# A change to a kernel

A Trainium2 kernel in raw Bass. Each change is traced through the code before it is run; then its result is given, and at the end why.

## The inputs

From the reference program:

~~~python
kernel_name = 'mk_prb_d1_jaxref_r8_0dc7c0'
_drawn_inputs = setup_inputs
def setup_inputs(seed: int=0):
    np.random.seed(seed)
    _w = jnp.asarray
    def _L0_attn_setup():
        import jax, jax.numpy as jnp
        import numpy as np
        HEADS = 16
        DIM_HEAD = 64
        RMS_EPS = 1e-12
        key = jax.random.key(seed)
        k1, k2, k3 = jax.random.split(key, 3)
        b, n, dim = (2, 256, 128)
        dim_inner = HEADS * DIM_HEAD
        x = jax.random.normal(k1, (b, n, dim), dtype=jnp.float32)
        gamma = jnp.ones((dim,), dtype=jnp.float32)
        w_qkv = jax.random.normal(k2, (dim, 3 * dim_inner), dtype=jnp.float32) * dim ** (-0.5)
        w_out = jax.random.normal(k3, (dim_inner, dim), dtype=jnp.float32) * dim_inner ** (-0.5)
        return {'x': x, 'gamma': gamma, 'w_qkv': w_qkv, 'w_out': w_out}
    _L0_attn_in = _L0_attn_setup()
    def _L0_ffn_setup():
        import jax, jax.numpy as jnp
        import numpy as np
        B, S, D, F, E = (2, 256, 128, 512, 8)
        LN_EPS = 1e-05
        def _layer_norm(x, gamma, beta):
            mu = jnp.mean(x, axis=-1, keepdims=True)
            var = jnp.mean(jnp.square(x - mu), axis=-1, keepdims=True)
            return (x - mu) * jax.lax.rsqrt(var + LN_EPS) * gamma + beta
        key = jax.random.key(seed)
        ks = jax.random.split(key, 8)
        def xavier(k, shape):
            fan_in, fan_out = (shape[-1], shape[-2])
            a = jnp.sqrt(6.0 / (fan_in + fan_out))
            return jax.random.uniform(k, shape, jnp.float32, -a, a)
        return {'tgt': jax.random.normal(ks[0], (B, S, D), jnp.float32), 'Wr': xavier(ks[1], (E, D)), 'br': jnp.zeros((E,), jnp.float32), 'W1': xavier(ks[2], (E, F, D)), 'b1': jnp.zeros((E, F), jnp.float32), 'W2': xavier(ks[3], (E, D, F)), 'b2': jnp.zeros((E, D), jnp.float32), 'gamma': jnp.ones((D,), jnp.float32), 'beta': jnp.zeros((D,), jnp.float32)}
    _L0_ffn_in = _L0_ffn_setup()
    _d = {'L0_attn_x': _L0_attn_in['x'], 'L0_attn_gamma': _L0_attn_in['gamma'], 'L0_attn_w_qkv': _L0_attn_in['w_qkv'], 'L0_attn_w_out': _L0_attn_in['w_out'], 'L0_ffn_Wr': _L0_ffn_in['Wr'], 'L0_ffn_br': _L0_ffn_in['br'], 'L0_ffn_W1': _L0_ffn_in['W1'], 'L0_ffn_b1': _L0_ffn_in['b1'], 'L0_ffn_W2': _L0_ffn_in['W2'], 'L0_ffn_b2': _L0_ffn_in['b2'], 'L0_ffn_gamma': _L0_ffn_in['gamma'], 'L0_ffn_beta': _L0_ffn_in['beta']}
    _x0 = _d['L0_attn_x']
    _d['L0_attn_x'] = jax.random.normal(jax.random.fold_in(jax.random.key(seed), 1), (4, 1024, 128), dtype=_x0.dtype)
    del _x0
    return _d
def setup_inputs(seed=0):
    import zlib
    import numpy as np
    out = dict(_drawn_inputs(seed))
    spreads = {'L0_attn_gamma': (1.0, 0.2),
     'L0_ffn_br': (0.0, 0.1),
     'L0_ffn_b1': (0.0, 0.1),
     'L0_ffn_b2': (0.0, 0.1),
     'L0_ffn_gamma': (1.0, 0.2),
     'L0_ffn_beta': (0.0, 0.1)}
    factors = {}
    for name, (base, spread) in spreads.items():
        noise = np.random.default_rng([zlib.crc32(name.encode()), seed]).standard_normal(out[name].shape)
        drawn = base * np.exp(spread * noise) if base else spread * noise
        out[name] = jnp.asarray(drawn.astype(out[name].dtype))
    for name, factor in factors.items():
        out[name] = (out[name] * factor).astype(out[name].dtype)
    return out
~~~

## The kernel

This version passes the check below. Parts that the changes do not touch are left out, as marked.

~~~python
from contextlib import ExitStack
import concourse.bass as bass
from concourse import mybir
ALU = mybir.AluOpType
ACT = mybir.ActivationFunctionType
AX_X = mybir.AxisListType.X
F32 = mybir.dt.float32
F32R = mybir.dt.float32r
BF16 = mybir.dt.bfloat16
I32 = mybir.dt.int32
U32 = mybir.dt.uint32
P = 128
BANK = 512
LN_EPS = 1e-5
RMS_EPS = 1e-12
TINY = 1e-30
MASKED = -1e30
def attention_and_experts(nc, x, attn_gamma, w_qkv, w_out, w_router, b_router,
                          w1, b1, w2, b2, ffn_gamma, ffn_beta, out):
    BATCH, SEQ, D = x.shape
    EXPERTS, FF, _ = w1.shape
    HEAD = 64
    HEADS = w_out.shape[0] // HEAD
    PAIRS = HEADS // 2
    TILES = SEQ // P
    ALL_TILES = BATCH * TILES
    HALVES = SEQ // BANK
    GROUP = BANK // P
    GROUPS = ALL_TILES // GROUP
    FT = FF // P
    SCALE = float(HEAD) ** -0.5
# ... lines 32 to 34 left out
    with ExitStack() as whole:
        def sb(ctx, name, shape, dt=F32):
            return ctx.enter_context(nc.sbuf_tensor(name, shape, dt))
        def ps(ctx, name, shape, dt=F32):
            return ctx.enter_context(nc.psum_tensor(name, shape, dt))
        def sem(name):
            return whole.enter_context(nc.semaphore(name))
# ... lines 42 to 45 left out
        ident = sb(whole, "ident", [P, P])
# ... lines 47 to 50 left out
        REGIONS = 2
        RT = ALL_TILES // REGIONS
        REGION = 2 * RT + EXPERTS - 1
        SORTED = REGIONS * REGION
        sorted_x = nc.dram_tensor("sorted_x", [SORTED * P, D], F32).ap()
        sorted_y = nc.dram_tensor("sorted_y", [SORTED * P, D], F32).ap()
        x_loaded = [sem(f"x_loaded{i}") for i in range(BATCH)]
        w1_loaded = [sem(f"w1_loaded{i}") for i in range(2)]
        w2_loaded = sem("w2_loaded")
# ... lines 60 to 64 left out
        nrm_ready = sem("nrm_ready")
        turned = sem("turned")
        act_read = sem("act_read")
        bank_free = [sem(f"bank_free{i}") for i in range(4)]
        logits_done = sem("logits_done")
        exp_asked = sem("exp_asked")
        exp_done = sem("exp_done")
        chosen_ready = sem("chosen_ready")
        counted = sem("counted")
        slots_ready = sem("slots_ready")
        scattered = [sem(f"scattered{i}") for i in range(REGIONS)]
        rows_loaded = [sem(f"rows_loaded{i}") for i in range(4)]
        rows_turned = sem("rows_turned")
        rows_hi = sem("rows_hi")
        rows_split = sem("rows_split")
        hidden_done = sem("hidden_done")
        hidden_copied = sem("hidden_copied")
        hidden_turned = sem("hidden_turned")
        relu_done = sem("relu_done")
        expert_out = sem("expert_out")
        expert_copied = sem("expert_copied")
        expert_stored = [sem(f"expert_stored{i}") for i in range(4)]
        waited = sem("waited")
        def rsqrt_guess(dve, v, y, t):
            yield dve.tensor_scalar(t.bitcast(I32), v.bitcast(I32), 1, None, ALU.logical_shift_right)
            yield dve.tensor_scalar(y.bitcast(I32), t.bitcast(I32), -1.0, float(0x5F3759DF), ALU.mult, ALU.add)
        def newton(dve, v, y, t):
            yield dve.tensor_tensor(t, y, y, ALU.mult)
            yield dve.scalar_tensor_tensor(out=t, in0=t, scalar=-0.5, in1=v, op0=ALU.mult, op1=ALU.mult)
            yield dve.scalar_tensor_tensor(out=y, in0=t, scalar=1.5, in1=y, op0=ALU.add, op1=ALU.mult)
        with ExitStack() as ph1:
            xn = sb(ph1, "xn", [P, ALL_TILES, D])
            nrm = sb(ph1, "nrm", [P, 2, TILES, D])
            w1_raw = sb(ph1, "w1_raw", [P, EXPERTS * FT, D])
            w2_raw = sb(ph1, "w2_raw", [P, EXPERTS, FF])
            w1T_hi = sb(ph1, "w1T_hi", [P, EXPERTS, FF], F32R)
            w1T_lo = sb(ph1, "w1T_lo", [P, EXPERTS, FF], F32R)
            w2T = sb(ph1, "w2T", [P, EXPERTS, FT, D])
            zeros = sb(ph1, "zeros", [P, SORTED * P // 13])
            wr_raw = sb(ph1, "wr_raw", [EXPERTS, D])
            b1_raw = sb(ph1, "b1_raw", [EXPERTS * FT, P])
# ... lines 106 to 112 left out
            before = sb(ph1, "before", [P, EXPERTS, EXPERTS])
# ... lines 114 to 138 left out
            ends = sb(ph1, "ends", [P, EXPERTS])
            small = sb(ph1, "small", [P, EXPERTS, EXPERTS])
            slot = sb(ph1, "slot", [P, RT, EXPERTS])
            past = sb(ph1, "past", [P, REGION, EXPERTS])
            expert_f = sb(ph1, "expert_f", [P, REGION])
            tile_expert = sb(ph1, "tile_expert", [P, SORTED], I32)
            rows = sb(ph1, "rows", [P, 4, D])
            rowsT_hi = sb(ph1, "rowsT_hi", [P, 2, P], F32R)
            rowsT_lo = sb(ph1, "rowsT_lo", [P, 2, P], F32R)
            hidden = w1_raw[:, 0:2 * FT].rearrange("p (i f) d -> p i (f d)", i=2)
            hiddenT = w1_raw[:, 2 * FT:4 * FT].rearrange("p (i f) d -> p i f d", i=2)
            result = sb(ph1, "result", [P, 4, D])
            bank = [ps(ph1, f"bank{i}", [P, BANK]) for i in range(4)]
            obank = [ps(ph1, f"obank{i}", [P, D]) for i in range(2)]
            lbank = ps(ph1, "lbank", [P, RT, EXPERTS])
            tbank = ps(ph1, "tbank", [P, BANK])
            turned_rows = [tbank[:, 0:P], lbank[:].rearrange("p t e -> p (t e)")]
            assert 2 * RT * EXPERTS <= BANK
            per_batch = TILES // GROUP
            units = [("wr", 0), ("b1", 0)]
            for b in range(2):
                for g in range(b * per_batch, (b + 1) * per_batch):
# ... lines 161 to 172 left out
            reads, n = {}, 0
            for u, (kind, _) in enumerate(units):
                if kind in ("w1", "n"):
                    n += 1
                    reads[u] = n
            xn_units = [u for u, (kind, _) in enumerate(units) if kind == "xn"]
            def tbank_counts(n):
                return tbank[:, n * P:(n + 1) * P].rearrange("p (t e) -> p t e", e=EXPERTS)
            def freed(u):
                return u // 4 + 1
            UNROLL = 4
            FIRST, LOOPS = 3, (SORTED - 4) // UNROLL
            def expert_steps(eng, step):
                for j in range(FIRST):
                    step(j, j, None)
                with eng.Fori(0, LOOPS) as i:
                    for k in range(UNROLL):
                        step(i * UNROLL + (FIRST + k), FIRST + k, i)
                for j in range(FIRST + LOOPS * UNROLL, SORTED + 3):
                    step(j, j, None)
            def has(j, i, tile):
                return i is not None or 0 <= j + tile < SORTED
            def expert_of(eng, tile):
                return eng.value_load(tile_expert[0:1, bass.ds(tile, 1)], min_val=0, max_val=EXPERTS - 1)
            def times(k, i, tile):
                n = (k + tile) // 4
                return n if i is None else i + n
            with nc.Block() as block:
                @block.sync
                def _(sp):
                    for b in range(BATCH):
                        sp.dma_start(acc[:, b * TILES:(b + 1) * TILES],
                                     x_tiles[:, b * TILES:(b + 1) * TILES]).then_inc(x_loaded[b], 16)
                    sp.wait_ge(set_up, 1)
                    flat = sorted_x.rearrange("(p a) d -> p (a d)", p=P)
                    width = SORTED * P // 13
                    for i in range(13):
                        sp.dma_start(flat[:, i * width:(i + 1) * width], zeros[:]).then_inc(zeroed, 16)
                    src = sorted_x.rearrange("(j p) d -> p j d", p=P)
                    def load(j, k, i):
                        sp.wait_ge(rows_turned, j + 1)
                        sp.dma_start(rows[:, k % 4], src[:, bass.ds(j, 1)].rearrange("p j d -> p (j d)")
                                     ).then_inc(rows_loaded[k % 4], 16)
                    for r in range(REGIONS):
                        sp.wait_ge(scattered[r], 16 * 2 * RT)
                        j = r * REGION
                        while j % 4:
                            load(j, j, None)
                            j += 1
                        rounds = ((r + 1) * REGION - j) // 4
                        with sp.Fori(0, rounds) as i:
                            for k in range(4):
                                load(i * 4 + (j + k), k, i)
                        for j in range(j + rounds * 4, (r + 1) * REGION):
                            load(j, j, None)
                @block.gpsimd
                def _(pool):
                    pool.memset(zeros[:], 0.0).then_inc(set_up, 1)
                    pool.memset(ident[:], 1.0)
                    pool.memset(ones[:], 1.0)
                    pool.memset(earlier[:], 1.0)
                    pool.memset(restart[:], 1.0)
                    pool.iota(tile_no_int[:], [[1, REGION]], base=0, channel_multiplier=0)
                    pool.memset(before[:], 1.0).then_inc(set_up, 1)
                    pool.wait_ge(set_up, 2)
                    pool.memset(restart[:, :, 0:1], 0.0)
                    pool.affine_select(out=ident[:], in_=ident[:], pattern=[[1, P]], compare_op=ALU.is_equal,
                                       fill=0.0, base=0, channel_multiplier=-1).then_inc(set_up, 1)
                    pool.affine_select(out=earlier[:], in_=earlier[:], pattern=[[1, P]], compare_op=ALU.is_gt,
                                       fill=0.0, base=0, channel_multiplier=-1).then_inc(set_up, 1)
                    pool.affine_select(out=before[:], in_=before[:], pattern=[[1, EXPERTS], [-1, EXPERTS]],
                                       compare_op=ALU.is_gt, fill=0.0, base=0,
                                       channel_multiplier=0).then_inc(set_up, 1)
                    pool.tensor_copy(tile_no[:], tile_no_int[:]).then_inc(set_up, 1)
                    pool.wait_ge(zeroed, 16 * 13)
                    for r in range(REGIONS):
                        pool.wait_ge(slots_ready, r + 1)
                        for t in range(r * RT, (r + 1) * RT):
                            for n in range(2):
                                pool.indirect_dma_start(
                                    sorted_x, bass.IndirectOffsetOnAxis(ap=slots[:, n, t:t + 1], axis=0),
                                    xn[:, t], None).then_inc(scattered[r], 16)
                @block.scalar
                def _(act):
# ... lines 257 to 263 left out
                    for i in range(2):
                        act.dma_start(w1_raw[:, i * half:(i + 1) * half],
                                      w1_src[:, i * half:(i + 1) * half]).then_inc(w1_loaded[i], 16)
                    act.dma_start(w2_raw[:], w2.rearrange("e d f -> d e f")).then_inc(w2_loaded, 16)
                    act.dma_start(b2_all[:], b2.partition_broadcast(P)).then_inc(small_loaded, 16)
                    def normed(b):
                        act.wait_ge(xn_ready, b + 1)
                        if b >= 2:
                            act.wait_ge(turned, units.index(("n", (b - 1) * per_batch - 1)) + 1)
                        for t in range(TILES):
                            ins = act.activation(nrm[:, b % 2, t], xn[:, b * TILES + t], ACT.Copy,
                                                 scale=nscale[:, b * TILES + t:b * TILES + t + 1])
                        ins.then_inc(nrm_ready, 1)
                    def evacuate(u):
                        kind, n = units[u]
                        src = bank[u % 4]
                        act.wait_ge(turned, u + 1)
                        cols = slice(n * BANK, (n + 1) * BANK)
                        if kind == "w1":
                            act.activation(w1T_hi[:, n], src[:], ACT.Copy).then_inc(act_read, 1)
                        elif kind == "n":
                            act.activation(nT[:, cols], src[:], ACT.Copy, scale=agamma[:, 0:1])
                            act.activation(nT_hi[:, cols], src[:], ACT.Copy,
                                           scale=agamma[:, 0:1]).then_inc(act_read, 1)
                        elif kind == "wr":
                            act.activation(wrT[:], src[:, 0:EXPERTS], ACT.Copy).then_inc(bank_free[u % 4], 1)
                        elif kind == "xn":
                            if n >= 2:
                                act.wait_ge(logits_done, n - 1)
                            act.activation(xnT[:, n % 2], src[:], ACT.Copy).then_inc(bank_free[u % 4], 1)
                        elif kind == "w2":
                            act.activation(w2T[:, n].rearrange("p f d -> p (f d)"), src[:],
                                           ACT.Copy).then_inc(bank_free[u % 4], 1)
                        elif kind == "b1":
                            act.activation(b1T[:], src[:, 0:EXPERTS * FT], ACT.Copy).then_inc(bank_free[u % 4], 1)
                    def exponentials(r):
                        act.wait_ge(exp_asked, r + 1)
                        act.activation(two[:, 1], gap[:], ACT.Exp).then_inc(exp_done, 1)
# ... lines 302 to 315 left out
                    def step(j, k, i):
                        if has(j, i, -1):
                            e = expert_of(act, j - 1)
                        if k == 0 and i is None:
                            rows_to_hi(0, 0)
                        if has(j, i, 1):
                            rows_to_hi(j + 1, k + 1)
                        if has(j, i, -1):
                            act.wait_ge(hidden_turned, j)
                            for f in range(FT):
                                ins = act.activation(hiddenT[:, (k - 1) % 2, f],
                                                     bank[2 + (k - 1) % 2][:, f * P:(f + 1) * P], ACT.Relu,
                                                     bias=b1T[:, bass.ds(e * FT + f, 1)])
                            ins.then_inc(relu_done, 1)
                        if has(j, i, -3):
                            act.wait_ge(expert_copied, j - 2 + 4)
                            act.dma_start(sorted_y[bass.ds((j - 3) * P, P), :],
                                          result[:, (k - 3) % 4]).then_inc(expert_stored[(k - 3) % 4], 16)
                    def rows_to_hi(j, k):
                        act.wait_ge(rows_turned, j + 1 + 4)
                        act.activation(rowsT_hi[:, k % 2], turned_rows[k % 2], ACT.Copy).then_inc(rows_hi, 1)
                    act.wait_ge(set_up, 7)
                    act.sem_inc(waited, 1)
                    expert_steps(act, step)
                    for n in range(4):
                        act.wait_ge(expert_stored[n], 16 * (1 + len(range(n, SORTED, 4))))
                @block.vector
                def _(dve):
                    steps = [0]
                    def then(ins):
                        steps[0] += 1
                        ins.then_inc(dve_step, 1)
                        dve.wait_ge(dve_step, steps[0])
                    dve.sem_inc(rows_turned, 4)
                    dve.sem_inc(expert_copied, 4)
                    for n in range(4):
                        dve.sem_inc(expert_stored[n], 16)
                    def layernorm(b):
                        tiles = slice(b * TILES, (b + 1) * TILES)
                        dve.wait_ge(x_loaded[b], 16)
                        for t in range(TILES):
                            ins = dve.bn_stats(stats[:, t], acc[:, b * TILES + t])
                        then(ins)
                        for t in range(TILES):
                            ins = dve.bn_aggr(moments[:, t], stats[:, t])
                        then(ins)
                        dve.tensor_scalar(mean[:, tiles], moments[:, :, 0], 1.0, None, ALU.mult)
                        dve.tensor_scalar(var2[:, 0], moments[:, :, 1], LN_EPS, None, ALU.add)
                        then(dve.tensor_scalar(var2[:, 1], moments[:, :, 1], float(D), TINY, ALU.mult, ALU.max))
                        for ins in rsqrt_guess(dve, var2[:], root[:], tmp[:]):
                            then(ins)
                        for _ in range(3):
                            for ins in newton(dve, var2[:], root[:], tmp[:]):
                                then(ins)
                        dve.tensor_scalar(rstd[:, tiles], root[:, 0], 1.0, None, ALU.mult)
                        then(dve.tensor_tensor(tmp[:, 0], root[:, 1], var2[:, 1], ALU.mult))
                        then(dve.tensor_tensor(tmp[:, 0], tmp[:, 0], root[:, 0], ALU.mult))
                        then(dve.tensor_scalar(tmp[:, 0], tmp[:, 0], RMS_EPS, None, ALU.max))
                        then(dve.reciprocal(tmp[:, 1], tmp[:, 0]))
                        then(dve.tensor_scalar(nscale[:, tiles], tmp[:, 1], float(D) ** 0.5, None, ALU.mult))
                        for t in range(b * TILES, (b + 1) * TILES):
                            ins = dve.tensor_scalar(xn[:, t], acc[:, t], mean[:, t:t + 1], rstd[:, t:t + 1],
                                                    ALU.subtract, ALU.mult)
                        ins.then_inc(xn_ready, 1)
# ... lines 380 to 393 left out
                    def router(r):
# ... lines 395 to 406 left out
                        then(dve.tensor_reduce(rank[:], more[:], AX_X, ALU.add))
                        dve.tensor_scalar(chosen[:], rank[:], 1.5, None, ALU.is_lt).then_inc(chosen_ready, 1)
                        dve.tensor_scalar(pick[:, 0], rank[:], 0.0, None, ALU.is_equal)
                        then(dve.tensor_scalar(pick[:, 1], rank[:], 1.0, None, ALU.is_equal))
# ... lines 411 to 470 left out
                    def rows_to_lo(j, k):
                        dve.wait_ge(rows_hi, j + 1)
                        dve.tensor_tensor(rowsT_lo[:, k % 2], turned_rows[k % 2], rowsT_hi[:, k % 2].bitcast(F32),
                                          ALU.subtract).then_inc(rows_split, 1)
                    def step(j, k, i):
                        if has(j, i, -2):
                            e = expert_of(dve, j - 2)
                        if k == 0 and i is None:
                            rows_to_lo(0, 0)
                        if has(j, i, 1):
                            rows_to_lo(j + 1, k + 1)
                        if has(j, i, 0):
                            dve.wait_ge(hidden_done, j + 1)
                            dve.tensor_copy(hidden[:, k % 2], bank[k % 2][:]).then_inc(hidden_copied, 1)
                        if has(j, i, -2):
                            dve.wait_ge(expert_stored[(k - 2) % 4], (times(k, i, -2) + 1) * 16)
                            dve.wait_ge(expert_out, j - 1)
                            dve.tensor_tensor(result[:, (k - 2) % 4], obank[k % 2][:],
                                              b2_all[:, bass.ds(e, 1)].rearrange("p e d -> p (e d)"),
                                              ALU.add).then_inc(expert_copied, 1)
                    expert_steps(dve, step)
                @block.tensor
                def _(pe):
                    def turn(u):
                        kind, n = units[u]
                        if u >= 4:
                            pe.wait_ge(bank_free[u % 4], freed(u - 4))
# ... lines 498 to 514 left out
                        else:
                            b = n // per_batch
                            pe.wait_ge(xn_ready if kind == "xn" else nrm_ready, b + 1)
                            for q in range(GROUP):
                                t = n * GROUP + q
                                src = xn[:, t] if kind == "xn" else nrm[:, b % 2, t % TILES]
                                ins = pe.transpose(dst[:, q * P:(q + 1) * P], src, ident[:])
                        ins.then_inc(turned, 1)
                    def logits(g):
                        u = units.index(("xn", g))
                        pe.wait_ge(bank_free[u % 4], freed(u))
                        if g == RT // GROUP:
                            pe.wait_ge(chosen_ready, 1)
                        for q in range(GROUP):
                            ins = pe.matmul(lbank[:, (g * GROUP + q) % RT], xnT[:, g % 2, q * P:(q + 1) * P], wrT[:],
                                            start=True, stop=True)
                        ins.then_inc(logits_done, 1)
                    def count(r):
                        pe.wait_ge(chosen_ready, r + 1)
                        pe.matmul(tbank_counts(0), earlier[:], chosen[:], start=True, stop=True)
                        pe.matmul(tbank_counts(1), ones[:], chosen[:], start=True, stop=True).then_inc(counted, 1)
# ... lines 536 to 552 left out
                    for u in range(half_units + groups, len(units)):
# ... lines 554 to 556 left out
                        turn(u)
                    for u in range(len(units) - 4, len(units)):
                        pe.wait_ge(bank_free[u % 4], freed(u))
                    pe.wait_ge(set_up, 7)
                    pe.sem_inc(waited, 1)
                    def turn_rows(j, k, i):
                        pe.wait_ge(rows_loaded[k % 4], (times(k, i, 0) + 1) * 16)
                        pe.transpose(turned_rows[k % 2], rows[:, k % 4], ident[:]).then_inc(rows_turned, 1)
                    def step(j, k, i):
                        if has(j, i, 0):
                            e_in = expert_of(pe, j)
                        if has(j, i, -2):
                            e_out = expert_of(pe, j - 2)
                        if k == 0 and i is None:
                            turn_rows(0, 0, None)
                        if has(j, i, 1):
                            turn_rows(j + 1, k + 1, i)
                        if has(j, i, -1):
                            pe.wait_ge(hidden_copied, j)
                            for f in range(FT):
                                ins = pe.transpose(bank[2 + (k - 1) % 2][:, f * P:(f + 1) * P],
                                                   hidden[:, (k - 1) % 2, f * P:(f + 1) * P], ident[:])
                            ins.then_inc(hidden_turned, 1)
                        if has(j, i, 0):
                            pe.wait_ge(rows_split, j + 1)
                            w_hi = w1T_hi[:, bass.ds(e_in, 1)].rearrange("p e f -> p (e f)")
                            w_lo = w1T_lo[:, bass.ds(e_in, 1)].rearrange("p e f -> p (e f)")
                            pe.matmul(bank[k % 2][:], rowsT_hi[:, k % 2], w_hi, start=True, stop=False)
                            pe.matmul(bank[k % 2][:], rowsT_hi[:, k % 2], w_lo, start=False, stop=False)
                            pe.matmul(bank[k % 2][:], rowsT_lo[:, k % 2], w_hi, start=False,
                                      stop=True).then_inc(hidden_done, 1)
                        if has(j, i, -2):
                            pe.wait_ge(relu_done, j - 1)
                            pe.wait_ge(expert_copied, j - 3 + 4)
                            for f in range(FT):
                                ins = pe.matmul(obank[k % 2][:], hiddenT[:, (k - 2) % 2, f],
                                                w2T[:, bass.ds(e_out, 1), f].rearrange("p e d -> p (e d)"),
                                                start=(f == 0), stop=(f == FT - 1))
                            ins.then_inc(expert_out, 1)
# ... lines 596 to 628 left out
        with ExitStack() as ph2:
# ... lines 630 to 635 left out
            RING = 4
# ... lines 637 to 664 left out
            LAST = [3, 11]
            CH = len(chunks)
            DIAG = [q0 == j * P for _, j, q0 in chunks]
            LAG = 3
            G = BATCH * 2
            MAX_AT = [1, 2, 3, 4, 5, 7, 9, 11]
            PROJECT_AT = [{0: 0, 1: 1, 3: 2, 5: 3}, {1: 4, 5: 5}]
            GATHER_AT = [(1, c) for c in (6, 7, 8, 9, 10, 11)] + [(2, c) for c in (1, 3, 5)]
            COMBINE_AT = [(3, c) for c in (0, 3, 6, 8)] + [(4, c) for c in (0, 3, 6, 8)] + [(5, c) for c in (0, 3, 6)]
            COMBINE_STEPS = 22
            Y_AT = [4, 7, 9]
# ... lines 676 to 713 left out
            def numbered(order):
                n, out_ = 0, []
                for o in order:
                    misc = o[0] in ("project", "shift", "y")
                    out_.append((*o, n if misc else None))
                    n += misc
                return out_
# ... lines 721 to 723 left out
            MISC = sum(o[-1] is not None for o in plan(False))
            assert MISC % 2 == 0
            first_units = [o[:3] for o in first if o[-1] is not None]
            def n_max(hp, g, t):
                return hp * (G * TILES) + (g * TILES + t)
            def n_chunk(hp, g, c):
                return hp * (G * CH) + (g * CH + c)
            def n_diag(hp, g, c):
                return hp * (G * sum(DIAG)) + (g * sum(DIAG) + sum(DIAG[:c]))
            def n_full(hp, g, c):
                return hp * (G * (CH - sum(DIAG))) + (g * (CH - sum(DIAG)) + c - sum(DIAG[:c]))
            def n_misc(hp, u, start):
                return (0 if start else MISC0) + hp * MISC + u
            def bank_of(u, start):
                return (u + MISC0) % 2 if start else u % 2
            def n_half(hp, g, half):
                return hp * (G * 2) + (g * 2 + half)
            def n_y(hp, g, n):
                return hp * (G * len(y_units)) + (g * len(y_units) + n)
            def n_batch(hp, p):
                return hp * BATCH + p
            def run(eng, walk):
                with eng.Fori(0, PAIRS - 1) as hp:
                    walk(hp, plan(False), False)
                walk(PAIRS - 1, plan(True), True)
            with nc.Block() as block:
                @block.sync
                def _(sp):
                    def weights(hp):
                        src = w_qkv.rearrange("d (s h c) -> d s h c", s=3, c=P)
                        sp.dma_start(w_raw[:], src[:, :, bass.ds(hp, 1)].rearrange("d s h c -> d (s h) c")
                                     ).then_inc(qkv_loaded, 16)
                    def out_weights(hp):
                        src = w_out.rearrange("(h s c) d -> c h s d", s=2, c=HEAD)
                        sp.dma_start(wo[0:HEAD, :, 0:D], src[:, bass.ds(hp, 1)].rearrange("c h s d -> c (h s) d")
                                     ).then_inc(wout_loaded, 16)
                    def copies(hp, p):
                        i = p % 2
                        sp.wait_ge(hi_done, n_batch(hp, p) * 8 + 8)
                        for s in range(2):
                            k_hi, q_hi = k_a[i][s][0:HEAD, :].bitcast(F32), q_a[i][s][0:HEAD, :].bitcast(F32)
                            sp.dma_start(k_a[i][s][HEAD:P, :].bitcast(F32), k_hi).then_inc(copies_done, 16)
                            sp.dma_start(q_b[i][s][0:HEAD, :].bitcast(F32), q_hi).then_inc(copies_done, 16)
                    weights(0)
                    sp.dma_start(fgamma[:], ffn_gamma.partition_broadcast(P)).then_inc(small2_loaded, 16)
                    sp.dma_start(fbeta[:], ffn_beta.partition_broadcast(P)).then_inc(small2_loaded, 16)
                    sp.wait_ge(attn_consts, 2)
                    out_weights(0)
                    copies(0, 0)
                    def walk(hp, order, last):
                        for o in order:
                            if o[0] == "project" and o[2] == 3:
                                copies(hp, o[1])
                            if o[0] == "gather" and o[1] == 0:
                                sp.wait_ge(group_taken, hp + 1)
                                sp.dma_start(x_row[:], x_tiles[:, bass.ds(hp * GROUP, GROUP)]).then_inc(x_again, 16)
                            if o[0] == "project" and o[1] == BATCH - 1 and o[2] == 5 and not last:
                                sp.wait_ge(misc_ready, n_misc(hp, o[3], False) + 1)
                                weights(hp + 1)
                        if not last:
                            sp.wait_ge(misc_ready, n_misc(hp, order[-1][3], False) + 1)
                            out_weights(hp + 1)
                        else:
                            sp.wait_ge(comb_step, PAIRS * COMBINE_STEPS)
                            for p in range(BATCH):
                                sp.wait_ge(y_added, n_y(hp, 2 * p + 1, len(y_units) - 1) + 2)
                                sp.dma_start(out_tiles[:, p * TILES:(p + 1) * TILES],
                                             acc[:, p * TILES:(p + 1) * TILES]).then_inc(stored, 16)
                            sp.wait_ge(stored, 16 * BATCH)
                    run(sp, walk)
                @block.gpsimd
                def _(pool):
                    pool.memset(wo[:], 0.0).then_inc(mask_zeroed, 1)
                    pool.memset(mask[:], 0.0).then_inc(mask_zeroed, 1)
                    for i in range(2):
                        pool.memset(v_hi[i][:, :, :, HEAD:HEAD + 1].bitcast(F32), 1.0).then_inc(mask_zeroed, 1)
                    pool.wait_ge(mask_zeroed, 4)
                    tri = mask[:, SEQ - P:SEQ]
                    pool.affine_select(out=tri, in_=tri, pattern=[[-1, P]], compare_op=ALU.is_ge, fill=MASKED,
                                       base=0, channel_multiplier=1).then_inc(attn_consts, 1)
                    pool.wait_ge(attn_consts, 1)
                    pool.memset(wo[HEAD:HEAD + 1, :, D:D + 1], 1.0).then_inc(attn_consts, 1)
                    n = 2
                    for i in range(2):
                        for s in range(2):
                            pool.wait_ge(attn_consts, n)
                            pool.memset(k_b[i][s][HEAD:HEAD + 2, :].bitcast(F32), 1.0).then_inc(attn_consts, 1)
                            n += 1
                    pool.wait_ge(attn_consts, n)
                    def walk(hp, order, last):
                        for o in order:
                            if o[0] == "gather" and o[1]:
                                n = o[1] - 1
                                pool.wait_ge(group_taken, hp + 1)
                                pool.sem_inc(waited, 1)
                                pool.indirect_dma_start(
                                    two_y[:, n], None, sorted_y,
                                    bass.IndirectOffsetOnAxis(ap=places[:, n:n + 1], axis=0)).then_inc(gathered, 16)
                            if o[0] != "score":
                                continue
                            _, g, c, _ = o
                            slot = (g * CH + c) % RING
                            pool.wait_ge(probs_ready, n_chunk(hp, g, c) + 1 + 2)
                            if DIAG[c]:
                                pool.sem_inc(waited, 1)
                                for tile in (probs[:, slot, 0:P], p_hi[:, slot, 0:P].bitcast(F32)):
                                    out_tile = p_hi[:, slot, 0:P] if tile.tensor.name == "p_hi" else tile
                                    ins = pool.affine_select(out=out_tile, in_=tile, pattern=[[1, P]],
                                                             compare_op=ALU.is_ge, fill=0.0, base=0,
                                                             channel_multiplier=-1)
                                ins.then_inc(diag_masked, 1)
                            else:
                                pool.tensor_tensor(p_lo[:, slot], probs[:, slot], p_hi[:, slot].bitcast(F32),
                                                   ALU.subtract).then_inc(full_split, 1)
                    run(pool, walk)
                @block.scalar
                def _(act):
                    act.sem_inc(probs_ready, 2)
                    act.sem_inc(heads_out[0], 1)
                    act.sem_inc(heads_out[1], 1)
                    def w_hi(hp):
                        act.wait_ge(qkv_loaded, hp * 16 + 16)
                        act.activation(wqk_hi[:], w_raw[:, 0:2], ACT.Copy).then_inc(wqk_hi_done, 1)
                    def project(hp, p, n, u, start):
                        i = p % 2
                        act.wait_ge(misc_ready, n_misc(hp, u, start) + 1)
                        src = misc_ps[bank_of(u, start)]
                        if n < 4:
                            dst, cols = (q_a, k_a)[n // 2][i], slice(n % 2 * BANK, (n % 2 + 1) * BANK)
                            for s in range(2):
                                act.activation(dst[s][0:HEAD, cols], src[s * HEAD:(s + 1) * HEAD, :],
                                               ACT.Copy).then_inc(hi_done, 1)
                        else:
                            t = (n - 4) * GROUP
                            act.activation(v_hi[i][:, t:t + GROUP, :, 0:HEAD],
                                           src[:].rearrange("p (t s c) -> p t s c", s=2, c=HEAD),
                                           ACT.Copy).then_inc(v_hi_done, 1)
                    def shifts(hp, g, half, u, start):
                        act.wait_ge(misc_ready, n_misc(hp, u, start) + 1)
                        dst = q_b[g // 2 % 2][g % 2]
                        act.activation(dst[HEAD:HEAD + 2, half * BANK:(half + 1) * BANK], misc_ps[bank_of(u, start)][0:2, :],
                                       ACT.Copy).then_inc(shift_done, 1)
                    w_hi(0)
                    for o in first:
                        if o[0] == "project":
                            project(0, o[1], o[2], o[3], True)
                        elif o[0] == "shift":
                            shifts(0, o[1], o[2], o[3], True)
                    def walk(hp, order, last):
                        for o in order:
                            kind, g, c, u = o
                            if kind == "score":
                                half, j, q0 = chunks[c]
                                width = (half + 1) * BANK - q0
                                act.wait_ge(scores_ready, n_chunk(hp, g, c) + 1)
                                act.wait_ge(pv_done, n_chunk(hp, g, c) + 1)
                                for p in (probs, p_hi):
                                    ins = act.activation(p[:, (g * CH + c) % RING, 0:width],
                                                         score_ps[(g * CH + c) % 2][:, 0:width], ACT.Exp,
                                                         scale=SCALE)
                                ins.then_inc(probs_ready, 1)
                            elif kind == "project":
                                project(hp, g, c, u, False)
                            elif kind == "weights":
                                w_hi(hp + 1)
                            elif kind == "shift":
                                shifts(hp, g, c, u, False)
                            elif kind == "pv" and c in LAST:
                                half = LAST.index(c)
                                cols = slice(half * BANK, (half + 1) * BANK)
                                act.wait_ge(pv_done, n_chunk(hp, g, c) + 1 + RING)
                                act.activation(heads[:, g % 2, cols], head_ps[0:HEAD + 1, cols],
                                               ACT.Copy).then_inc(heads_out[half], 1)
                    run(act, walk)
                @block.vector
                def _(dve):
                    def w_lo(hp):
                        dve.wait_ge(wqk_hi_done, hp + 1)
                        dve.tensor_tensor(wqk_lo[:], w_raw[:, 0:2], wqk_hi[:].bitcast(F32),
                                          ALU.subtract).then_inc(wqk_split, 1)
# ... lines 904 to 921 left out
                    def maximum(hp, g, t):
# ... lines 923 to 925 left out
                        if g or t >= 2:
                            dve.wait_ge(max_taken, n_max(hp, g, t) - 1)
                        dve.sem_inc(waited, 1)
                        dve.tensor_tensor_reduce(out=unread[:, t % 2, 0:width], in0=src, in1=mask[:, SEQ - width:SEQ],
                                                 scale=1.0, scalar=MASKED, op0=ALU.add, op1=ALU.max,
# ... lines 931 to 941 left out
                    def then(hp, ins):
                        steps[0] += 1
                        ins.then_inc(comb_step, 1)
                        dve.wait_ge(comb_step, hp * COMBINE_STEPS + steps[0])
                        dve.sem_inc(waited, 1)
                    def combine(hp, part):
                        toks, over = bass.ds(hp * GROUP, GROUP), [P, GROUP, D]
# ... lines 949 to 994 left out
                    def add_y(hp, g, n, u):
                        t0, tiles = y_units[n]
                        src = misc_ps[bank_of(u, False)][:, 0:tiles * (D + 1)].rearrange("p (t d) -> p t d", t=tiles)
                        dve.wait_ge(misc_ready, n_misc(hp, u, False) + 1)
                        dve.reciprocal(rden[:, u % 2, 0:tiles], src[:, :, D]).then_inc(recip_done, 1)
                        dve.wait_ge(recip_done, n_y(hp, g, n) + 1)
                        for t in range(tiles):
                            row = acc[:, g // 2 * TILES + t0 + t]
                            ins = dve.scalar_tensor_tensor(out=row, in0=src[:, t, 0:D], scalar=rden[:, u % 2, t:t + 1],
                                                           in1=row, op0=ALU.mult, op1=ALU.add)
                        ins.then_inc(y_added, 1)
# ... lines 1006 to 1015 left out
                    def walk(hp, order, last):
                        for o in order:
# ... lines 1018 to 1026 left out
                            elif kind == "gather" and g == 0:
                                dve.tensor_copy(places[:].rearrange("p (n q) -> p n q", n=2),
                                                slots[:, :, bass.ds(hp * GROUP, GROUP)]).then_inc(group_taken, 1)
                            elif kind == "combine":
                                combine(hp, g)
# ... lines 1032 to 1093 left out
                    def shifts(hp, g, half, u, start):
                        dst = misc_bank(hp, u, start)
                        pe.wait_ge(max_split, n_half(hp, g, half) + 1)
                        for q in range(GROUP):
                            ins = pe.transpose(dst[0:2, q * P:(q + 1) * P],
                                               shift[:, g % 2, half * GROUP + q, :].bitcast(F32), ident[:])
                        ins.then_inc(misc_ready, 1)
                    def score(hp, g, c):
                        half, j, q0 = chunks[c]
                        i, s = g // 2 % 2, g % 2
                        dst = score_ps[(g * CH + c) % 2][:, 0:(half + 1) * BANK - q0]
                        keys, qs = slice(j * P, (j + 1) * P), slice(q0, (half + 1) * BANK)
                        pe.wait_ge(probs_ready, n_chunk(hp, g, c) + 1)
                        if j == 0:
                            pe.wait_ge(shift_done, n_half(hp, g, half) + 1)
                        pe.matmul(dst, k_a[i][s][:, keys], q_a[i][s][:, qs], start=True, stop=False)
                        pe.matmul(dst, k_b[i][s][:, keys], q_b[i][s][:, qs], start=False,
                                  stop=True).then_inc(scores_ready, 1)
# ... lines 1112 to 1168 left out
_INS = ['L0_attn_x', 'L0_attn_gamma', 'L0_attn_w_qkv', 'L0_attn_w_out', 'L0_ffn_Wr', 'L0_ffn_br', 'L0_ffn_W1',
        'L0_ffn_b1', 'L0_ffn_W2', 'L0_ffn_b2', 'L0_ffn_gamma', 'L0_ffn_beta']
_OUTS = [((4, 1024, 128), 'float32')]
def kernel(**inputs):
# ... lines 1173 to 1178 left out
    for name in _INS:
        a = _np.ascontiguousarray(inputs[name])
        arrays[f"in_{name}_dram"] = a
        args.append(nc.dram_tensor(f"in_{name}_dram", a.shape, _mybir.dt.from_np(a.dtype), kind="ExternalInput").ap())
    for i, (shape, dtype) in enumerate(_OUTS):
        dt = _mybir.dt.from_np(_np.dtype(dtype))
        args.append(nc.dram_tensor(f"out_{i}_dram", shape, dt, kind="ExternalOutput").ap())
# ... lines 1186 to 1190 left out
~~~

## The check

Each version is built for the chip and then run in the instruction-level simulator with its race detector on. The run must end, and the outputs must be finite and agree with the reference within bounds. A version can fail by a data race, a semaphore race, a deadlock, NaN or inf, wrong values, a read of memory that it has not written, or a refusal by the build. The simulator fills memory that was never written with NaN and refuses most reads of bytes that still belong to an earlier tile. The race detector takes semaphore waits and drains, with what follows from them, as order. Queue order serves between TensorE's matmuls and transposes, except in the row-tile case below; on another engine it does not order a compute instruction's write after an earlier compute instruction's read, whatever the distance. It also counts as data races, when nothing orders them, two engines on one PSUM bank and 32-partition quadrant, reads included; two matmuls from different row tiles of one tiling mode into one bank and quadrant; and two Pool instructions in which different Q7 cores both read or both write the same 16 partitions, the cores being counted from each operand's start partition. A wait on an engine's compute instruction covers its earlier compute instructions. Most reads of SBUF or PSUM bytes last written under another tensor's name are refused, padding included.

## Change 1, to the kernel above

~~~diff
--- before.py
+++ after.py
@@ -73,7 +73,7 @@
         counted = sem("counted")
         slots_ready = sem("slots_ready")
         scattered = [sem(f"scattered{i}") for i in range(REGIONS)]
-        rows_loaded = [sem(f"rows_loaded{i}") for i in range(4)]
+        rows_loaded = [sem(f"rows_loaded{i}") for i in range(2)]
         rows_turned = sem("rows_turned")
         rows_hi = sem("rows_hi")
         rows_split = sem("rows_split")
@@ -83,7 +83,7 @@
         relu_done = sem("relu_done")
         expert_out = sem("expert_out")
         expert_copied = sem("expert_copied")
-        expert_stored = [sem(f"expert_stored{i}") for i in range(4)]
+        expert_stored = [sem(f"expert_stored{i}") for i in range(3)]
         waited = sem("waited")
         def rsqrt_guess(dve, v, y, t):
             yield dve.tensor_scalar(t.bitcast(I32), v.bitcast(I32), 1, None, ALU.logical_shift_right)
@@ -93,6 +93,9 @@
             yield dve.scalar_tensor_tensor(out=t, in0=t, scalar=-0.5, in1=v, op0=ALU.mult, op1=ALU.mult)
             yield dve.scalar_tensor_tensor(out=y, in0=t, scalar=1.5, in1=y, op0=ALU.add, op1=ALU.mult)
         with ExitStack() as ph1:
+            LOAD = 3
+            RESULTS = 3
+            assert REGION % LOAD == 0
             xn = sb(ph1, "xn", [P, ALL_TILES, D])
             nrm = sb(ph1, "nrm", [P, 2, TILES, D])
             w1_raw = sb(ph1, "w1_raw", [P, EXPERTS * FT, D])
@@ -142,12 +145,13 @@
             past = sb(ph1, "past", [P, REGION, EXPERTS])
             expert_f = sb(ph1, "expert_f", [P, REGION])
             tile_expert = sb(ph1, "tile_expert", [P, SORTED], I32)
-            rows = sb(ph1, "rows", [P, 4, D])
             rowsT_hi = sb(ph1, "rowsT_hi", [P, 2, P], F32R)
             rowsT_lo = sb(ph1, "rowsT_lo", [P, 2, P], F32R)
+            rows = w2_raw[:, 0:2].rearrange("p a b -> p (a b)")[:, 0:2 * LOAD * D].rearrange(
+                "p (i q d) -> p i q d", i=2, q=LOAD)
             hidden = w1_raw[:, 0:2 * FT].rearrange("p (i f) d -> p i (f d)", i=2)
             hiddenT = w1_raw[:, 2 * FT:4 * FT].rearrange("p (i f) d -> p i f d", i=2)
-            result = sb(ph1, "result", [P, 4, D])
+            result = sb(ph1, "result", [P, RESULTS, D])
             bank = [ps(ph1, f"bank{i}", [P, BANK]) for i in range(4)]
             obank = [ps(ph1, f"obank{i}", [P, D]) for i in range(2)]
             lbank = ps(ph1, "lbank", [P, RT, EXPERTS])
@@ -180,8 +184,9 @@
                 return tbank[:, n * P:(n + 1) * P].rearrange("p (t e) -> p t e", e=EXPERTS)
             def freed(u):
                 return u // 4 + 1
-            UNROLL = 4
-            FIRST, LOOPS = 3, (SORTED - 4) // UNROLL
+            UNROLL = 2 * LOAD
+            FIRST = 3
+            LOOPS = (SORTED - FIRST - 1) // UNROLL
             def expert_steps(eng, step):
                 for j in range(FIRST):
                     step(j, j, None)
@@ -194,9 +199,9 @@
                 return i is not None or 0 <= j + tile < SORTED
             def expert_of(eng, tile):
                 return eng.value_load(tile_expert[0:1, bass.ds(tile, 1)], min_val=0, max_val=EXPERTS - 1)
-            def times(k, i, tile):
-                n = (k + tile) // 4
-                return n if i is None else i + n
+            def times(k, i, ring):
+                n = k // ring
+                return n if i is None else i * (UNROLL // ring) + n
             with nc.Block() as block:
                 @block.sync
                 def _(sp):
@@ -209,22 +214,23 @@
                     for i in range(13):
                         sp.dma_start(flat[:, i * width:(i + 1) * width], zeros[:]).then_inc(zeroed, 16)
                     src = sorted_x.rearrange("(j p) d -> p j d", p=P)
-                    def load(j, k, i):
-                        sp.wait_ge(rows_turned, j + 1)
-                        sp.dma_start(rows[:, k % 4], src[:, bass.ds(j, 1)].rearrange("p j d -> p (j d)")
-                                     ).then_inc(rows_loaded[k % 4], 16)
+                    def load(m, slot):
+                        sp.wait_ge(rows_turned, m * LOAD + 1)
+                        sp.dma_start(rows[:, slot], src[:, bass.ds(m * LOAD, LOAD)]).then_inc(rows_loaded[slot], 16)
+                    sp.wait_ge(turned, units.index(("w2", 1)) + 1)
+                    loads = REGION // LOAD
                     for r in range(REGIONS):
                         sp.wait_ge(scattered[r], 16 * 2 * RT)
-                        j = r * REGION
-                        while j % 4:
-                            load(j, j, None)
-                            j += 1
-                        rounds = ((r + 1) * REGION - j) // 4
+                        m = r * loads
+                        if m % 2:
+                            load(m, 1)
+                            m += 1
+                        rounds = ((r + 1) * loads - m) // 2
                         with sp.Fori(0, rounds) as i:
-                            for k in range(4):
-                                load(i * 4 + (j + k), k, i)
-                        for j in range(j + rounds * 4, (r + 1) * REGION):
-                            load(j, j, None)
+                            for slot in range(2):
+                                load(i * 2 + (m + slot), slot)
+                        if m + 2 * rounds < (r + 1) * loads:
+                            load(m + 2 * rounds, 0)
                 @block.gpsimd
                 def _(pool):
                     pool.memset(zeros[:], 0.0).then_inc(set_up, 1)
@@ -330,15 +336,15 @@
                         if has(j, i, -3):
                             act.wait_ge(expert_copied, j - 2 + 4)
                             act.dma_start(sorted_y[bass.ds((j - 3) * P, P), :],
-                                          result[:, (k - 3) % 4]).then_inc(expert_stored[(k - 3) % 4], 16)
+                                          result[:, k % RESULTS]).then_inc(expert_stored[k % RESULTS], 16)
                     def rows_to_hi(j, k):
-                        act.wait_ge(rows_turned, j + 1 + 4)
+                        act.wait_ge(rows_turned, j + 1 + (LOAD + 1))
                         act.activation(rowsT_hi[:, k % 2], turned_rows[k % 2], ACT.Copy).then_inc(rows_hi, 1)
                     act.wait_ge(set_up, 7)
                     act.sem_inc(waited, 1)
                     expert_steps(act, step)
-                    for n in range(4):
-                        act.wait_ge(expert_stored[n], 16 * (1 + len(range(n, SORTED, 4))))
+                    for n in range(RESULTS):
+                        act.wait_ge(expert_stored[n], 16 * (1 + len(range(n, SORTED, RESULTS))))
                 @block.vector
                 def _(dve):
                     steps = [0]
@@ -346,9 +352,9 @@
                         steps[0] += 1
                         ins.then_inc(dve_step, 1)
                         dve.wait_ge(dve_step, steps[0])
-                    dve.sem_inc(rows_turned, 4)
+                    dve.sem_inc(rows_turned, LOAD + 1)
                     dve.sem_inc(expert_copied, 4)
-                    for n in range(4):
+                    for n in range(RESULTS):
                         dve.sem_inc(expert_stored[n], 16)
                     def layernorm(b):
                         tiles = slice(b * TILES, (b + 1) * TILES)
@@ -483,9 +489,9 @@
                             dve.wait_ge(hidden_done, j + 1)
                             dve.tensor_copy(hidden[:, k % 2], bank[k % 2][:]).then_inc(hidden_copied, 1)
                         if has(j, i, -2):
-                            dve.wait_ge(expert_stored[(k - 2) % 4], (times(k, i, -2) + 1) * 16)
+                            dve.wait_ge(expert_stored[(k - 2) % RESULTS], times(k - 2, i, RESULTS) * 16 + 16)
                             dve.wait_ge(expert_out, j - 1)
-                            dve.tensor_tensor(result[:, (k - 2) % 4], obank[k % 2][:],
+                            dve.tensor_tensor(result[:, (k - 2) % RESULTS], obank[k % 2][:],
                                               b2_all[:, bass.ds(e, 1)].rearrange("p e d -> p (e d)"),
                                               ALU.add).then_inc(expert_copied, 1)
                     expert_steps(dve, step)
@@ -560,8 +566,10 @@
                     pe.wait_ge(set_up, 7)
                     pe.sem_inc(waited, 1)
                     def turn_rows(j, k, i):
-                        pe.wait_ge(rows_loaded[k % 4], (times(k, i, 0) + 1) * 16)
-                        pe.transpose(turned_rows[k % 2], rows[:, k % 4], ident[:]).then_inc(rows_turned, 1)
+                        slot = k // LOAD % 2
+                        if k % LOAD == 0:
+                            pe.wait_ge(rows_loaded[slot], times(k, i, 2 * LOAD) * 16 + 16)
+                        pe.transpose(turned_rows[k % 2], rows[:, slot, k % LOAD], ident[:]).then_inc(rows_turned, 1)
                     def step(j, k, i):
                         if has(j, i, 0):
                             e_in = expert_of(pe, j)
~~~

### Trace

1. Hunks in order.
   - `rows_loaded` goes from 4 semaphores to 2, and `expert_stored` from 4 to 3.
   - `LOAD = 3`, `RESULTS = 3` and `assert REGION % LOAD == 0` are added.
   - `rows` stops being its own tensor and becomes a view of `w2_raw[:, 0:2]`. `result` shrinks to 3 slots.
   - `UNROLL` becomes 6, and `LOOPS` is rewritten.
   - `times(k, i, ring)` gets a new meaning.
   - SP's `load` moves three row tiles at once, behind a new wait on `turned`.
   - ACT's store slot, its `rows_turned` offset and its final waits change.
   - DVE's initial increments, its store wait and its result slot change.
   - PE's `turn_rows` waits only at `k % LOAD == 0`.

2. Constants. BATCH 4 and SEQ 1024 give TILES 8, ALL_TILES 32 and RT 16. EXPERTS 8 gives REGION 2*16+7 = 39 and SORTED 78. 39 % 3 = 0, so the assert holds. FF is 512, so FT is 4. There are 13 loads per region, 26 in all.

3. Step coverage. `LOOPS` = (78-3-1)//6 = 12. The prologue runs j = 0..2, the loop runs j = 6i+k with k = 3..8 (3..74), and the tail is `range(75, 81)`. In the loop `has` is always true: at j = 3, j-3 = 0, and at j = 74, j+1 = 75 < 78. The tail's last step, j = 80, stores tile 77. No step is lost or doubled.

4. Do the static slots match the real tile? 6 is a multiple of 2, 3 and 6, so k%2, k%3 and k//3%2 equal those of j. For `times`, ring 3 gives 2i + k//3 = j//3, and ring 6 gives i + k//6 = j//6. The tail has k = j and i None, which gives the same numbers. This closes.

5. SP loads.
   - r=0: m=0, rounds = 13//2 = 6, so loads 0..11 run in the loop. Then 12 < 13 gives `load(12, 0)`.
   - r=1: m=13 is odd, so `load(13, 1)` runs and m becomes 14. Rounds = (26-14)//2 = 6, giving 14..25; 26 < 26 is false.
   - Each slot equals m%2 and each gets 13 loads.
   - The last source tiles are 75..77, within 78. Load 12 covers 36..38 and load 13 covers 39..41, so no load crosses from region 0 into rows whose scatter has not been awaited.

6. Shapes. `rows[:, slot]` is [128, 3, 128], and `src[:, bass.ds(m * LOAD, LOAD)]` is [128, 3, 128]. The view takes 2*3*128 = 768 of the 1024 elements of `w2_raw[:, 0:2]`, contiguous in a partition, so partitions come from dim 0 only. The run-time offset is a sum times a constant, the form that `(j - 3) * P` already has.

7. Can a load overwrite rows that PE still has to read? Load m waits for `rows_turned` at 3m+1. DVE adds 4 at the start, so PE must have turned 3m-3 = 3(m-1) tiles, the last being the last tile of load m-2. For m=0 the wait is for 1 and for m=1 it is for 4; both are met by DVE's single increment. For m=2 it is 7, i.e. tiles 0..2 turned. For m=25 it is 76, i.e. 72 tiles, 0..71, and load 23 held 69..71. The slot is free each time. PE cannot supply the early counts, since its first increment follows load 0, which itself needs DVE's increment.

8. Does PE read a row before it has landed? Waits come at tiles 0, 3, 6 and so on. Tile 0 waits for `rows_loaded[0]` at 16, tile 3 for `rows_loaded[1]` at 16. At i=0, k+1=6 the wait is on slot 0 at (0+1)*16+16 = 32, its second load, m=2. At i=0, k+1=9 it is on slot 1 at 32, load 3. At i=11, k+1=9, tile 75, it is on slot 1 at (11+1)*16+16 = 208 = 13*16, which is load 25. Tiles 76 and 77 follow in PE's order under that wait. Could partial increments of two loads mix on one semaphore, the hazard that the Trainium skill's DMA page describes? Load m+2 needs tiles of load m turned, hence load m's full count already observed. No mixing.

9. ACT's `rows_to_hi` waits for j+1+(LOAD+1) = j+5, as before. It still names tile j's transpose. `turned_rows` reuse is unchanged: PE turns tile j after step j-2 has waited for `rows_split` at j-1.

10. The aliased storage. Who else touches the first 768 elements of `w2_raw`? ACT's DMA writes them under `w2_loaded`. Turns of ("w2",0) and ("w2",1) read them, judging by `w2T[:, n]` in `evacuate`; the exact lines in `turn` and the order in `units` are left out. SP waits for `turned` at `units.index(("w2", 1)) + 1`, and `ins.then_inc(turned, 1)` sits on the last transpose of a unit. A wait on a PE compute instruction covers its earlier compute instructions, so unit ("w2",0) is covered if it is earlier. PE's reads follow the DMA that filled the buffer. ACT's evacuation reads PSUM, not `w2_raw`.

11. Names and NaN. Row bytes are written by SP's DMA through `w2_raw` and read through `w2_raw`, the same tensor. All three tiles of a slot are fully written before their reads. Region bytes in `sorted_x` are zeroed and scattered before `scattered[r]` reaches 512.

12. Can the new SP wait close a cycle? Before it SP has issued all x loads and the 13 zero writes. The turns of phase 1 depend on the x loads, on ACT, on DVE and on GpSimd's set-up; the row loads feed only `turn_rows`, which begins after PE's waits for the last banks. Nothing before ("w2",1) needs a row load on printed lines.

13. Result ring. DVE writes tile t = j-2 to slot t%3 after waiting for `expert_stored[t%3]` at 16*(t//3)+16. t=0,1,2 need 16, the initial value. t=3 needs 32, tile 0 stored. t=77 needs 16*26, i.e. 25 stores on slot 2, tiles 2..74. ACT reads slot k%3 = (k-3)%3 for tile j-3 after `expert_copied` reaches j-2+4. The two indices agree.

14. Does three slots instead of four deadlock? DVE at step j needs store j-5, issued in ACT step j-2. That ACT step needs row tile j-1 turned, hidden tile j-3 turned and tile j-5 copied. PE's turns for those need DVE's `hidden_copied` of tile j-3 and earlier splits, all before DVE step j. No cycle.

15. ACT's final waits: `len(range(n, 78, 3))` = 26 for n = 0, 1, 2, so 16*27 = 432. That is 16 from DVE plus 26 stores, exactly. All of `sorted_y` has landed before phase 2 gathers.

16. Other users. Printed callers of `times` both use the new arguments. SBUF shrinks by 2 KiB for `rows` and 512 B for one result slot. PE's unrolled body grows to 12 `value_load`s from 8; whether registers suffice is not shown by printed lines, and the Trainium skill does not say.

17. Weighing. No printed line yields a fault. The riskiest new access is SP's DMA into `w2_raw[:, 0:2]`. It is closed against the old weights by `sp.wait_ge(turned, units.index(("w2", 1)) + 1)` and against PE's row reads by the wait at `m * LOAD + 1`. What remains is the unseen unit order and register pressure. The forecast is that the version passes.

Verdict before the run: it passes the check (chance of passing: 90 in 100).

### Result

The version passed the check.

## Why change 1 passed

A near version failed with a data race:

~~~text
RaceCondition: Single-core race (core 0)
WRITE(w2_raw) without proper synchronization with prior op READ(w2_raw) which is PE instruction #69, but this WRITE is only synchronized with PE instructions through #52. The current op is SDMA packets on HWDGE queue of SP (qSPDynamicHW) engines 0,1,2,3,4,5,6,7,8,9,10,11,12,13,14,15 (#17 on engine 0).
Prior Instruction I-1947 :  PE Matmult wait:S[w2_loaded]>=16 out=[dt.float32@bank2_set:[[512, 128], [1, 128]]] in=[dt.float32@ident_set:[[128, 128], [1, 128]], dt.float32@w2_raw_set:[[4096, 128], [1, 128]]] start_tensor_calc=True stop_tensor_calc=True is_transpose=True tile_size=(128, 128) tile_position=(0, 0) 
[cut]
~~~

From that version to this one:

~~~diff
--- before.py
+++ after.py
@@ -218,4 +218,5 @@
                         sp.wait_ge(rows_turned, m * LOAD + 1)
                         sp.dma_start(rows[:, slot], src[:, bass.ds(m * LOAD, LOAD)]).then_inc(rows_loaded[slot], 16)
+                    sp.wait_ge(turned, units.index(("w2", 1)) + 1)
                     loads = REGION // LOAD
                     for r in range(REGIONS):
~~~

The riskiest place is the move of `rows` into `w2_raw[:, 0:2]`. Those bytes hold the raw w2 weights of experts 0 and 1, which PE transposes in the phase 1 units, and SP then overwrites them with row loads. The line that keeps this right is `sp.wait_ge(turned, units.index(("w2", 1)) + 1)`, placed before the first load.

The near version lacks only that line. Its message names an SP queue DMA that writes `w2_raw` against a PE transpose, instruction #69, that reads it after `w2_loaded`. The write was ordered only through PE #52. So `sp.wait_ge(scattered[r], 16 * 2 * RT)` reaches back to some PE work, but not as far as that transpose. For the first loads `rows_turned` adds nothing, because DVE's `sem_inc(rows_turned, LOAD + 1)` already meets the waits for 1 and 4.

With the line, `ins.then_inc(turned, 1)` on unit ("w2", 1)'s last transpose orders it and PE's earlier ones before the load. The rule, from the check's text, is that a wait on an engine's compute instruction covers its earlier compute instructions. Later overwrites are held by `sp.wait_ge(rows_turned, m * LOAD + 1)`, which requires the last tile of load m-2 to be turned. That the near version would corrupt expert weights on a chip is possible; not run.

The trace in hindsight. The forecast was right. Step 10 decided it: it found the alias and the `turned` wait that closes it. Step 7 closed the reuse between loads; its counts hold on recount, 3m-3 tiles turned and 72 tiles for m=25. Step 10 rested on left-out lines of `turn` and of the `units` order; the near message confirms a PE read of `w2_raw` that waits on `w2_loaded`, and the pass fits ("w2",0) standing before ("w2",1). The pass also settles for the simulator step 12's question of a cycle, and it settles step 16's open question of registers for 12 `value_load`s in PE's unrolled body.

To carry over. When a buffer becomes a view of storage that an earlier stage still reads, find the last reader of exactly those bytes and check that the first new write waits on it. The waits for the new data's own producers may reach only an earlier point of that reader's queue.
